# A change to a kernel

A Trainium2 kernel in raw Bass. Each change is traced through the code before it is run; then its result is given, and at the end why.

## The inputs

From the reference program:

~~~python
kernel_name = 'mk_decoder_postln_d1_seqx_r4_54f300'
~~~

The reference program's inputs, by name, type and shape:

~~~text
x: float32 [1, 2048, 256]
ctx_1024: float32 [1, 1601, 256]
L0_attn_wq: float32 [256, 256]
L0_attn_bq: float32 [256]
L0_attn_wk: float32 [256, 256]
L0_attn_bk: float32 [256]
L0_attn_wv: float32 [256, 256]
L0_attn_bv: float32 [256]
L0_attn_wo: float32 [256, 256]
L0_attn_bo: float32 [256]
L0_xattn_learnable_matrix: float32 [256, 256]
L0_ffn_shared_w1: float32 [1024, 256]
L0_ffn_shared_w2: float32 [256, 1024]
L0_ffn_experts_w1: float32 [8, 1024, 256]
L0_ffn_experts_w2: float32 [8, 256, 1024]
L0_ffn_gate_w: float32 [8, 256]
~~~

## The kernel

This version passes the check below. Parts that the changes do not touch are left out, as marked.

~~~python
import numpy as np
import concourse.bass as bass
from concourse import mybir
from contextlib import ExitStack
S = 2048
D = 256
H = 16
DH = D // H
CTX = 1601
HID = 1024
NE = 8
P = 128
DC = D // P
NT = S // P
QB = 512
NQ = S // QB
TPQ = QB // P
HC = HID // P
CT = (CTX + P - 1) // P
CLAST = CTX - (CT - 1) * P
EPS = 1e-5
NX = NE + 1
WE = 2 * DC * HID
WU = NX * WE // H
TB = 2
TW = TB * P
FULL = 2 * S // TW
HALVES = NE - 1
HALF_STEPS = (HALVES + TB - 1) // TB
COLUMNS = 2 * S // P
# ... lines 31 to 36 stand in the diff
MROW = SLOTS * DH
MAX_ROWS = (MROW, GROUP + MROW)
MAX_DMAS = 16 * len(MAX_ROWS)
NSTACK = 4
QUADS = [(qb, 4 * k) for qb in range(NQ) for k in range(qb + 1)]
NQUAD = len(QUADS)
def cut_pieces():
    whole, share = [], {1: [], 2: []}
    for t in range(NT):
        for c in range(0, (t + 1) * P, QB):
            w = min(QB, (t + 1) * P - c)
            if w // P in share:
                share[w // P].append((t, c, w))
# ... lines 50 to 55 left out
PIECES = cut_pieces()
WIDTH = [sum(w for _, _, w in piece) for piece in PIECES]
NPIECE = len(PIECES)
VW = 32
LAST_QUAD = [max(s for s, (b, _) in enumerate(QUADS) if b == qb) for qb in range(NQ)]
STACK_DMAS = 16 * 2 * 2 * SLOTS
NRING = 3
SCORE_TILES = ((0, 1), (2, 3))
DIAGONAL_TILES = ((0, 3), (1, 2))
EARLY_QUADS = tuple(range(6, NQUAD))
PLACES = (("", "wd", ""), ("ww", "w", "nw"), ("", "ww", ""), ("dw", "w", "w"), ("", "ww", "Fwp"),
          ("", "wn", ""), ("ww", "d", ""), ("ww", "n", "w"), ("qMT", "wd", "nw"), ("", "ww", "wp"))
OTHERS = {"M": ("max", 1), "F": ("fold", -1), "T": ("turn", -1)}
# ... lines 69 to 82 left out
EARLY_PIECES = [x for s in EARLY_QUADS for place in DEALT[s] for x in place if x not in OTHERS]
def ring_of(h):
    def entry(s, x):
        kind, ahead = OTHERS[x] if x in OTHERS else ("piece", 2 if s in EARLY_QUADS else 1)
        return (kind, h + ahead, 0 if x in OTHERS else x)
    return [[[y for y in (entry(s, x) for x in place) if 0 <= y[1] < H] for place in places] for s, places in enumerate(DEALT)]
RING = [ring_of(h) for h in range(H)]
RING_END = [("fold", H - 1, 0), ("turn", H - 1, 0)]
ENTRIES = [x for quads in RING for places in quads for place in places for x in place] + RING_END
ENTRY_AT = {x: e for e, x in enumerate(ENTRIES)}
TAKEN = [sum(x[0] != "fold" for x in ENTRIES[0:e + 1]) for e in range(len(ENTRIES))]
FOLDS = [sum(x[0] == "fold" for x in ENTRIES[0:e + 1]) for e in range(len(ENTRIES))]
# ... lines 95 to 100 stand in the diff
    return 0 if group == part else 1
def form_piece(nc, bank, qstack, kstack, ident16, hide_keys, slot, n, group):
    at = 0
    for t, c, w in PIECES[n]:
        diagonal = c + w == (t + 1) * P
        rows = group_rows(group, MROW)
        mm = nc.tensor.matmul(bank[:, at:at + w], qstack[rows, slot, t * P:(t + 1) * P],
                              kstack[rows, slot, c:c + w], start=True, stop=not diagonal)
        at += w
        if diagonal:
            rows = group_rows(group, GROUP)
            for part, (a, b) in enumerate(((0, P), (GROUP, P))):
                copy = hide_half(group, part)
                mm = nc.tensor.matmul(bank[:, at - P + a:at - P + b], ident16[rows, copy], hide_keys[rows, copy, a:b],
                                      start=False, stop=part == 1)
    return mm
def reduce_piece(nc, X, ALU, bank, partial, n):
    found = partial[:].rearrange("p t b -> p (t b)")
    places = [t * NQ + c // QB for t, c, _ in PIECES[n]]
    step = places[1] - places[0] if len(places) > 1 else 1
    assert places == list(range(places[0], places[-1] + 1, step))
    return nc.vector.tensor_reduce(out=found[:, places[0]:places[-1] + 1:step],
                                   in_=bank[:, 0:WIDTH[n]].rearrange("p (k w) -> p k w", k=len(places)), axis=X, op=ALU.max)
def load_stack(sp, qstack, kstack, q_split, k_split, h, slot, signal):
    for group in range(2):
        for s in range(SLOTS):
# ... lines 127 to 132 stand in the diff
    ACT = mybir.ActivationFunctionType
    X = mybir.AxisListType.X
    q_split = nc.dram_tensor("q_split", (2, D, S), f16).ap()
    k_split = nc.dram_tensor("k_split", (2, D, S), f16).ap()
    w_split_d = nc.dram_tensor("w_split_d", (2, P, NX * WE), f16).ap()
    rows_d = nc.dram_tensor("rows_d", (S, D), f32).ap()
    by_token = nc.dram_tensor("by_token", (2 * S + NCOL * P, D), f32).ap()
    whole = ExitStack()
    with whole:
        def keep(name, shape, dt):
            return whole.enter_context(nc.sbuf_tensor(name, shape, dt))
        res = keep("res", [P, NT, D], f32)
        mats = keep("mats", [P, 2 * DC * D], f32)
        wo_split = mats[:, 0:DC * D].bitcast(f16).rearrange("p (s c n) -> p s c n", s=2, c=DC)
        xm = mats[:, DC * D:].rearrange("p (c n) -> p c n", c=DC)
        gate_split = keep("gate_split", [P, 2, DC, NE], f16)
        ident32 = keep("ident32", [P, P], f32)
        eps_col = keep("eps_col", [P, 1], f32)
        with ExitStack() as two:
            attn = two.enter_context(nc.sbuf_tensor("attn", [P, NT, DH + D], f32))
            with ExitStack() as three:
                bo_rows = three.enter_context(nc.sbuf_tensor("bo_rows", [P, D], f32))
                values = three.enter_context(nc.sbuf_tensor("values", [P, H, NT, VW], f32))
                qstack = three.enter_context(nc.sbuf_tensor("qstack", [P, NSTACK, S], f16))
                kstack = three.enter_context(nc.sbuf_tensor("kstack", [P, NSTACK, S], f16))
                ident16 = three.enter_context(nc.sbuf_tensor("ident16", [P, 2, P], bf16))
                hide_keys = three.enter_context(nc.sbuf_tensor("hide_keys", [P, 2, P], bf16))
                partial = three.enter_context(nc.sbuf_tensor("partial", [P, NT, NQ], f32))
                neg_max = three.enter_context(nc.sbuf_tensor("neg_max", [P, NT], f32))
                max_row = three.enter_context(nc.sbuf_tensor("max_row", [NT, P], f16))
                hide_queries = three.enter_context(nc.sbuf_tensor("hide_queries", [P, 2, P], bf16))
                zeros16 = three.enter_context(nc.sbuf_tensor("zeros16", [P, P], bf16))
                ones16 = three.enter_context(nc.sbuf_tensor("ones16", [P, QB], bf16))
                fold = three.enter_context(nc.sbuf_tensor("fold", [P, VW], f32))
                w_scale = three.enter_context(nc.sbuf_tensor("w_scale", [P, 1], f32))
                stack_in = [three.enter_context(nc.semaphore(f"stack_in{n}")) for n in range(NSTACK)]
                max_in = three.enter_context(nc.semaphore("max_in"))
# ... lines 170 to 173 left out
                attend(nc, f32, f16, bf16, ALU, ACT, X, q_split, k_split, w_all, w_split_d, res, bo_rows, ident32,
                       attn, values, qstack, kstack, ident16, hide_keys, partial, neg_max, max_row,
                       hide_queries, zeros16, ones16, fold, w_scale, stack_in, max_in)
            weights = two.enter_context(nc.sbuf_tensor("weights", [P, 2, NX * WE], f16))
            finish(nc, f32, f16, u32, ALU, ACT, X, res, attn, mats, wo_split, xm, gate_split, ident32, eps_col, w_split_d,
                   weights, rows_d, by_token, out)
def project(nc, f32, f16, ALU, ACT, x, xT, ctx_n, ctxT, wq, wk, wv, wo, b_qk, bv, bo, lm, gT,
            q_split, k_split, res, wo_split, xm, gate_split, bo_rows, ident32, eps_col,
            attn, values, qstack, kstack, ident16, hide_keys, partial, X, neg_max, max_row,
            hide_queries, zeros16, ones16, fold, w_scale, stack_in, max_in):
    es = ExitStack()
    with es:
        def sb(name, shape, dt):
# ... lines 187 to 224 stand in the diff
            for n, w in enumerate((wq, wk)):
                sp.dma_start(w_in[:, n], w.rearrange("(c p) n -> p c n", p=P)).then_inc(qk_w_in, 16)
            for q in range(NQ):
                cols = slice(q * QB, (q + 1) * QB)
# ... lines 229 to 305 stand in the diff
                nc.gpsimd.dma_start(kstack[row:row + 1, :, :].rearrange("o n s -> o (n s)"), ones_row[:]).then_inc(stacks_set, 16)
            nc.gpsimd.affine_select(out=ident16[:, 0], in_=ident16[:, 0], compare_op=ALU.not_equal, fill=1.0,
                                    base=0, pattern=[[-1, P]], channel_multiplier=1).then_inc(pool_done, 1)
            nc.gpsimd.affine_select(out=hide_keys[:, 0], in_=hide_keys[:, 0], compare_op=ALU.is_ge, fill=NEG,
                                    base=0, pattern=[[-1, P]], channel_multiplier=1).then_inc(pool_done, 1)
            nc.gpsimd.affine_select(out=ident32[:], in_=ident32[:], compare_op=ALU.not_equal, fill=1.0,
                                    base=0, pattern=[[-1, P]], channel_multiplier=1).then_inc(pool_done, 1)
# ... lines 313 to 319 stand in the diff
            nc.gpsimd.memset(ones16[:], 1.0).then_inc(pool_done, 1)
            nc.gpsimd.memset(w_scale[:], WSCALE).then_inc(pool_done, 1)
            nc.gpsimd.memset(fold[:], 0.0).then_inc(fold_set, 1)
            for r in range(P // VW):
                pool.wait_ge(fold_set, 1 + r)
                nc.gpsimd.affine_select(out=fold[:], in_=fold[:], compare_op=ALU.not_equal, fill=1.0,
# ... lines 326 to 449 stand in the diff
    es = ExitStack()
    with es:
        def sb(name, shape, dt):
            return es.enter_context(nc.sbuf_tensor(name, shape, dt))
        def sem(name):
            return es.enter_context(nc.semaphore(name))
        probs = sb("probs", [P, 2, TPQ * QB], f32)
        acc_sb = sb("acc_sb", [P, 2, NQ, QB], f32)
        folded = sb("folded", [P, QB], f32)
        inv = sb("inv", [P, 2, TPQ, NQ, 1], f32)
        w_in = sb("a_w_in", [P, 2, WU], f32)
        w_out = sb("a_w_out", [P, 2, 2, WU], f16)
        scores = [es.enter_context(nc.psum_tensor(f"scores{i}", [P, 2 * QB], f32)) for i in range(2)]
        ring = [es.enter_context(nc.psum_tensor(f"ring{i}", [P, QB], f32)) for i in range(NRING)]
        acc = es.enter_context(nc.psum_tensor("acc", [P, QB], f32))
        scores_ready, exp_done = sem("scores_ready"), sem("exp_done")
        ring_ready, ring_done, fold_copied = sem("ring_ready"), sem("ring_done"), sem("fold_copied")
        max_found = sem("max_found")
        pv_done, acc_copied = sem("pv_done"), sem("acc_copied")
        inv_ready = sem("inv_ready")
        w_loaded = [sem(f"w_loaded{n}") for n in range(2)]
        w_stored = [sem(f"w_stored{n}") for n in range(2)]
        w_scaled, w_hi, w_lo, biased = sem("w_scaled"), sem("w_hi"), sem("w_lo"), sem("biased")
        def wait_taken(engine, e):
            if ENTRIES[e][0] == "fold":
                engine.wait_ge(fold_copied, FOLDS[e])
            else:
                engine.wait_ge(ring_done, TAKEN[e])
# ... lines 478 to 490 left out
        def _(sp):
            def load_weights(h):
                if h >= 2:
                    sp.wait_ge(w_lo, h - 1)
                sp.dma_start(w_in[:, h % 2], w_all[:, h * WU:(h + 1) * WU]).then_inc(w_loaded[h % 2], 16)
            for h in range(2):
                load_weights(h)
            for h in range(H):
                if h + 1 < H:
                    sp.wait_ge(ring_done, TAKEN[ENTRY_AT["max", h + 1, 0]])
                    for row in MAX_ROWS:
                        sp.dma_start(qstack[row:row + 1, (h + 1) % NSTACK, :], max_row[:, :]).then_inc(max_in, 16)
# ... lines 503 to 513 left out
        def _(pool):
            for h in range(H):
# ... lines 516 to 518 left out
                nc.gpsimd.tensor_tensor(w_in[:, h % 2], w_in[:, h % 2], w_scale[:].broadcast_to([P, WU]),
                                        ALU.mult).then_inc(w_scaled, 1)
                pool.wait_ge(w_scaled, h + 1)
                nc.gpsimd.tensor_copy(w_out[:, h % 2, 0], w_in[:, h % 2]).then_inc(w_hi, 1)
                pool.wait_ge(w_hi, h + 1)
                nc.gpsimd.tensor_tensor(w_out[:, h % 2, 1], w_in[:, h % 2], w_out[:, h % 2, 0],
                                        ALU.subtract).then_inc(w_lo, 1)
                if h == 1:
                    for g in range(NQ):
                        tiles = slice(g * TPQ, (g + 1) * TPQ)
                        nc.gpsimd.tensor_tensor(res[:, tiles], res[:, tiles],
                                                bo_rows[:].rearrange("p (o d) -> p o d", o=1).broadcast_to([P, TPQ, D]),
                                                ALU.add).then_inc(biased, 1)
            pool.wait_ge(biased, NQ)
        @block.scalar
        def _(act):
            def exps(h, s):
                quad = h * NQUAD + s
                for half in range(2):
                    first, w = span(s, half)
                    act.wait_ge(scores_ready, 2 * (2 * quad + half + 1))
                    if half == 0 and quad >= 2:
# ... lines 541 to 547 stand in the diff
            def copy_folded(h):
                e = ENTRY_AT["fold", h, 0]
                act.wait_ge(ring_ready, e + 1)
                if h > 0:
                    act.wait_ge(ring_ready, ENTRY_AT["turn", h - 1, 0] + 1)
                nc.scalar.activation(folded[:], ring[e % NRING][:], ACT.Copy).then_inc(fold_copied, 1)
            for h in range(H):
                for s in range(NQUAD):
                    exps(h, s)
                    if s == 0 and h > 0:
                        copy_acc(h - 1, NQ - 1)
                    for qb in range(NQ - 1):
# ... lines 560 to 566 left out
        def _(pe):
            def scores_half(h, s, half):
                qb, k0 = QUADS[s]
                quad, slot = h * NQUAD + s, h % NSTACK
                if quad >= 1:
                    pe.wait_ge(exp_done, 2 * (quad - 1) + half + 1)
                diagonal = k0 == qb * TPQ
                for group, (j, at, w) in enumerate(halves_of(s)[half]):
                    kt = k0 + j
                    used = group_rows(group, MROW + 1)
                    mm = nc.tensor.matmul(scores[half][:, at:at + w], kstack[used, slot, kt * P:(kt + 1) * P],
                                          qstack[used, slot, (qb + 1) * QB - w:(qb + 1) * QB],
                                          start=True, stop=not diagonal)
                    if not diagonal:
                        mm.then_inc(scores_ready, 1)
                if diagonal:
                    for part, b in enumerate((GROUP, P)):
                        for group, (j, at, w) in enumerate(halves_of(s)[half]):
                            copy, used = hide_half(group, part), group_rows(group, GROUP)
                            mm = nc.tensor.matmul(scores[half][:, at:at + b], ident16[used, copy],
                                                  hide_queries[used, copy, 0:b], start=False, stop=part == 1)
                            if part == 1:
                                mm.then_inc(scores_ready, 1)
            def weigh(h, s):
                qb, k0 = QUADS[s]
                pe.wait_ge(exp_done, 2 * (h * NQUAD + s) + 2)
# ... lines 593 to 602 left out
                mm.then_inc(pv_done, 1)
# ... lines 604 to 615 left out
            def through_ring(items):
                for item in items:
# ... lines 618 to 620 left out
                    if e >= NRING:
                        wait_taken(pe, e - NRING)
                    if kind == "piece":
                        group = given.index(min(given))
                        given[group] += WIDTH[n]
                        mm = form_piece(nc, bank, qstack, kstack, ident16, hide_keys, g % NSTACK, n, group)
                    elif kind == "max":
                        pe.wait_ge(max_found, g)
                        mm = nc.tensor.transpose(bank[0:NT, 0:P], neg_max[:], ident32[:])
                    elif kind == "fold":
                        mm = fold_sums(bank, g)
                    else:
                        mm = turn_sums(bank, g)
                    mm.then_inc(ring_ready, 1)
            for h in range(H):
                pe.wait_ge(max_in, h * MAX_DMAS + MAX_DMAS)
                for s in range(NQUAD):
                    ahead = h + (2 if s in EARLY_QUADS else 1)
                    if ahead < H and s in (0, EARLY_QUADS[0]):
                        pe.wait_ge(stack_in[ahead % NSTACK], (ahead // NSTACK + 1) * STACK_DMAS)
# ... lines 641 to 650 left out
        def _(dve):
            def normalise(bank, h):
                turned = bank[:].rearrange("p (t b v) -> p t b v", t=TPQ, b=NQ)
                tiles = attn[:].rearrange("p (b t) d -> p t b d", t=TPQ)
                nc.vector.reciprocal(inv[:, h % 2], turned[:, :, :, DH:DH + 1]).then_inc(inv_ready, 1)
                dve.wait_ge(inv_ready, h + 1)
                nc.vector.tensor_tensor(tiles[:, :, :, (h + 1) * DH:(h + 2) * DH], turned[:, :, :, 0:DH],
                                        inv[:, h % 2].broadcast_to([P, TPQ, NQ, DH]), ALU.mult).then_inc(ring_done, 1)
            for e, (kind, g, n) in enumerate(ENTRIES):
                bank = ring[e % NRING]
                if kind == "fold":
                    continue
                dve.wait_ge(ring_ready, e + 1)
                if kind == "piece":
                    reduce_piece(nc, X, ALU, bank, partial, n).then_inc(ring_done, 1)
                    if e == LAST_PIECE[g]:
                        dve.wait_ge(ring_done, TAKEN[e])
                        nc.vector.tensor_reduce(out=neg_max[:], in_=partial[:], axis=X, op=ALU.max,
                                                negate=True).then_inc(max_found, 1)
# ... lines 670 to 676 stand in the diff
    if not isinstance(address, int):
        engine.to_reg(address)
def finish(nc, f32, f16, u32, ALU, ACT, X, res, attn, mats, wo_split, xm, gate_split, ident32, eps_col, w_split_d,
           weights, rows_d, by_token, out):
    es = ExitStack()
    with es:
        def sb(name, shape, dt):
            return es.enter_context(nc.sbuf_tensor(name, shape, dt))
        def sem(name):
            return es.enter_context(nc.semaphore(name))
        HEAD = 4
        R0, H0 = HEAD, HEAD + FULL
# ... lines 689 to 694 left out
        NG = 4
# ... lines 696 to 714 left out
        XR, YR = 2 * TB * D * 2, 3 * TB * D * 2
# ... lines 716 to 718 left out
        at = XR // 2
# ... lines 720 to 732 left out
        at = COLUMNS * NE + FULL * NE + 2 * NE * FULL
# ... lines 734 to 740 left out
        before = sb("before", [P, P], f32)
# ... lines 742 to 776 left out
        tps = [es.enter_context(nc.psum_tensor(f"turned{i}", [P, DC, QB], f32)) for i in range(2)]
        ops = [es.enter_context(nc.psum_tensor(f"ops{i}", [P, TPQ, D], f32)) for i in range(2)]
# ... lines 779 to 786 left out
        shared_in, routed_in = sem("shared_in"), sem("routed_in")
        turned, hi_done, lo_done = sem("turned"), sem("hi_done"), sem("lo_done")
        product, added, stats_done, aggr_done = sem("product"), sem("added"), sem("stats_done"), sem("aggr_done")
        sd_done, rstd_done, shift_done, ln_done = sem("sd_done"), sem("rstd_done"), sem("shift_done"), sem("ln_done")
# ... lines 791 to 797 left out
        f_turned, x_hi, x_lo = sem("f_turned"), sem("x_hi"), sem("x_lo")
# ... lines 799 to 947 left out
            def first_half_x(n, parity):
                w = groups(n) * P
                act.wait_ge(f_turned, n + 1)
                if not isinstance(n, int) or n >= 2:
                    act.wait_ge(h_ready, n * NB - NB)
                nc.scalar.activation(xT[:, parity, 0, :, 0:w], f_tps[parity][:, :, 0:w], ACT.Copy).then_inc(x_hi, 1)
# ... lines 954 to 1305 left out
            def second_half_x(n, parity):
                w = groups(n) * P
                dve.wait_ge(x_hi, n + 1)
                nc.vector.tensor_tensor(xT[:, parity, 1, :, 0:w], f_tps[parity][:, :, 0:w], xT[:, parity, 0, :, 0:w],
                                        ALU.subtract).then_inc(x_lo, 1)
# ... lines 1311 to 1427 left out
~~~

## The check

Each version is built for the chip and then run in the instruction-level simulator with its race detector on. The run must end, and the outputs must be finite and agree with the reference within bounds. A version can fail by a data race, a semaphore race, a deadlock, NaN or inf, wrong values, a read of memory that it has not written, or a refusal by the build. The simulator fills memory that was never written with NaN and refuses most reads of bytes that still belong to an earlier tile.

## Change 1, to the kernel above

~~~diff
--- before.py
+++ after.py
@@ -31,6 +31,7 @@
 NCOL = COLUMNS + NE
 NEG = -1.0e30
 WSCALE = 256.0
+QK_SCALE = DH ** -0.5
 Q_HALF, K_HALF = (0, 0, 1), (0, 1, 0)
 SLOTS = len(Q_HALF)
 GROUP = P // 2
@@ -95,6 +96,7 @@
 LAST_PIECE = {g: e for e, (kind, g, _) in enumerate(ENTRIES) if kind == "piece"}
 VFIRST = NT - 5
 FIRST_PIECES = [*range(NPIECE), *EARLY_PIECES]
+FIRST_STACK = 4 * NQ - 4
 def group_rows(group, rows):
     return slice(group * GROUP, group * GROUP + rows)
 def hide_half(group, part):
@@ -127,6 +129,13 @@
             at = group * GROUP + s * DH
             for dst, src, half in ((qstack, q_split, Q_HALF[s]), (kstack, k_split, K_HALF[s])):
                 sp.dma_start(dst[at:at + DH, slot, :], src[half, bass.ds(h * DH, DH), :]).then_inc(signal, 16)
+def load_first_stack(queue, stack, qk16, what, h, signal):
+    for group in range(2):
+        for s in range(SLOTS):
+            at = group * GROUP + s * DH
+            queue.dma_start(stack[at:at + DH, h, :], qk16[h * DH:(h + 1) * DH, 0, what, (Q_HALF, K_HALF)[what][s], :]).then_inc(signal, 16)
+def pieces_behind(kind, n):
+    return {"qk": max(0, min(n - FIRST_STACK, 2)), "v": 1, "t": 2 if n % 3 == 0 and n < CT - 1 else 1, "m": n % 2}[kind]
 def decoder_layer(nc, x, xT, ctx_n, ctxT, wq, wk, wv, wo, b_qk, bv, bo, lm, w_all, gT, out):
     f32, f16, bf16, u32 = mybir.dt.float32, mybir.dt.float16, mybir.dt.bfloat16, mybir.dt.uint32
     ALU = mybir.AluOpType
@@ -187,38 +196,40 @@
             return es.enter_context(nc.sbuf_tensor(name, shape, dt))
         def sem(name):
             return es.enter_context(nc.semaphore(name))
-        xT_sb = sb("xT_sb", [P, DC, S], f32)
+        xT_sb = attn[:].rearrange("p t d -> p (t d)")[:, 0:DC * S].rearrange("p (c n) -> p c n", c=DC)
         x_split = sb("x_split", [P, 2, DC, S], f16)
+        t_act = x_split[:].rearrange("p a c n -> p (a c n)").bitcast(f32)[:, 0:CT * D].rearrange("p (t d) -> p t d", d=D)
         w_in = sb("w_in", [P, 4, DC, D], f32)
         w_split = sb("w_split", [P, 3, 2, DC, D], f16)
         g_in = sb("g_in", [P, DC, NE], f32)
         lm_sb = sb("lm_sb", [P, DC, D], f32)
         ctxT_sb = sb("ctxT_sb", [P, DC, CTX], f32)
         ctx_sb = sb("ctx_sb", [P, CT, D], f32)
-        t_act = sb("t_act", [P, CT, D], f32)
         b_cols = sb("b_cols", [P, 2, DC], f32)
         ones_row = sb("ones_row", [P, NSTACK * S // P], f16)
-        bq_scaled = sb("bq_scaled", [P, DC], f32)
         bv_rows = sb("bv_rows", [P, D], f32)
-        qk32 = sb("qk32", [P, 2, QB], f32)
-        qk16 = sb("qk16", [P, 4, 2, QB], f16)
-        proj = [es.enter_context(nc.psum_tensor(f"proj{i}", [P, QB], f32)) for i in range(2)]
-        vps = [es.enter_context(nc.psum_tensor(f"vps{i}", [P, D], f32)) for i in range(2)]
-        tps = [es.enter_context(nc.psum_tensor(f"tps{i}", [P, D], f32)) for i in range(2)]
-        mps = es.enter_context(nc.psum_tensor("mps", [P, DC, D], f32))
+        qk16 = sb("qk16", [P, DC, 2, 2, S], f16)
+        qk_ps = [es.enter_context(nc.psum_tensor(f"qk_ps{i}", [P, QB], f32)) for i in range(3)]
+        piece_ps = [es.enter_context(nc.psum_tensor(f"piece_ps{i}", [P, QB], f32)) for i in range(NRING)]
+        vt_ps = [es.enter_context(nc.psum_tensor(f"vt_ps{i}", [P, QB], f32)) for i in range(2)]
+        mps = qk_ps[0][:].rearrange("p (c n) -> p c n", c=DC)
         xT_in = [sem(f"xT_in{q}") for q in range(NQ)]
-        qk_w_in, vo_w_in, small_in, ctx_in, res_in = sem("qk_w_in"), sem("vo_w_in"), sem("small_in"), sem("ctx_in"), sem("res_in")
+        qk_w_in, vo_w_in, qk_bias_in, small_in = sem("qk_w_in"), sem("vo_w_in"), sem("qk_bias_in"), sem("small_in")
+        ctx_in, res_in, qk_stored = sem("ctx_in"), sem("res_in"), sem("qk_stored")
         piece_ready, piece_done = sem("piece_ready"), sem("piece_done")
         first_max_found, first_max_turned, first_max_row = sem("first_max_found"), sem("first_max_turned"), sem("first_max_row")
         fold_set = sem("fold_set")
-        pool_zeroed, pool_done, stacks_set, swapped = sem("pool_zeroed"), sem("pool_done"), sem("stacks_set"), sem("swapped")
-        hi_done, split_done = sem("hi_done"), sem("split_done")
-        qk_ready, qk_copied, qk_hi, qk_lo = sem("qk_ready"), sem("qk_copied"), sem("qk_hi"), sem("qk_lo")
-        qk_stored = [sem(f"qk_stored{n}") for n in range(4)]
-        bias_scaled = sem("bias_scaled")
-        v_ready, v_done = sem("v_ready"), sem("v_done")
+        pool_zeroed, pool_done, stacks_set = sem("pool_zeroed"), sem("pool_done"), sem("stacks_set")
+        swapped, queries_swapped = sem("swapped"), sem("queries_swapped")
+        qk_w_hi, qk_w_lo, x_hi, x_lo, vo_hi, vo_lo = sem("qk_w_hi"), sem("qk_w_lo"), sem("x_hi"), sem("x_lo"), sem("vo_hi"), sem("vo_lo")
+        qk_ready, qk_hi, qk_lo = sem("qk_ready"), sem("qk_hi"), sem("qk_lo")
+        v_ready, v_copied, v_done = sem("v_ready"), sem("v_copied"), sem("v_done")
         t_ready, t_done, m_ready, m_copied = sem("t_ready"), sem("t_done"), sem("m_ready"), sem("m_copied")
-        OTHERS = 4 * (NQ - 1) + 1
+        NG = 4 * NQ
+        NG0 = NG // DC
+        OTHERS = NG0 + 3
+        def group_of(g):
+            return g // NG0, g % NG0 // 2, g % 2
         block = es.enter_context(nc.Block())
         @block.sync
         def _(sp):
@@ -229,77 +240,83 @@
                 sp.dma_start(xT_sb[:, :, cols], xT[:, cols].rearrange("(c p) n -> p c n", p=P)).then_inc(xT_in[q], 16)
             for n, w in enumerate((wv, wo)):
                 sp.dma_start(w_in[:, 2 + n], w.rearrange("(c p) n -> p c n", p=P)).then_inc(vo_w_in, 16)
-            for q in range(NQ):
-                for n in range(4):
-                    sp.wait_ge(qk_lo, 4 * q + n + 1)
-                    what, c = n // 2, n % 2
-                    for half in range(2):
-                        sp.dma_start((q_split, k_split)[what][half, c * P:(c + 1) * P, q * QB:(q + 1) * QB],
-                                     qk16[:, n, half, :]).then_inc(qk_stored[n], 16)
-                if q < DC:
-                    sp.dma_start(ctxT_sb[:, q, :], ctxT[q * P:(q + 1) * P, :]).then_inc(ctx_in, 16)
-                if q == 1:
-                    sp.dma_start(lm_sb[:], lm.rearrange("(c p) n -> p c n", p=P)).then_inc(ctx_in, 16)
-            for n in range(4):
-                sp.wait_ge(qk_stored[n], 16 * 2 * NQ)
-            load_stack(sp, qstack, kstack, q_split, k_split, 0, 0, stack_in[0])
+            sp.dma_start(g_in[:], gT.rearrange("(c p) n -> p c n", p=P)).then_inc(small_in, 16)
+            sp.dma_start(bo_rows[:], bo.partition_broadcast(P)).then_inc(small_in, 16)
+            sp.dma_start(bv_rows[:], bv.partition_broadcast(P)).then_inc(small_in, 16)
+            for c in range(DC):
+                sp.dma_start(ctxT_sb[:, c, :], ctxT[c * P:(c + 1) * P, :]).then_inc(ctx_in, 16)
+            sp.dma_start(lm_sb[:], lm.rearrange("(c p) n -> p c n", p=P)).then_inc(ctx_in, 16)
             sp.dma_start(ctx_sb[:, 0:CT - 1, :], ctx_n[0:(CT - 1) * P, :].rearrange("(t p) d -> p t d", p=P)).then_inc(ctx_in, 16)
             sp.dma_start(ctx_sb[0:CLAST, CT - 1, :], ctx_n[(CT - 1) * P:CTX, :]).then_inc(ctx_in, 16)
+            sp.wait_ge(qk_lo, NG0)
+            load_first_stack(sp, qstack, qk16, 0, 0, stack_in[0])
+            for what, stack in enumerate((qstack, kstack)):
+                load_first_stack(sp, stack, qk16, what, 1, stack_in[1])
             sp.dma_start(res[:], x.rearrange("(t p) d -> p t d", p=P)).then_inc(res_in, 16)
-            for h in range(1, NSTACK):
-                load_stack(sp, qstack, kstack, q_split, k_split, h, h, stack_in[h])
+            for h in range(2, NSTACK):
+                for what, stack in enumerate((qstack, kstack)):
+                    load_first_stack(sp, stack, qk16, what, h, stack_in[h])
+            sp.wait_ge(qk_lo, NG)
+            for c in range(DC):
+                for what, split in enumerate((q_split, k_split)):
+                    sp.dma_start(split[:, c * P:(c + 1) * P, :].rearrange("a p n -> p a n"), qk16[:, c, what]).then_inc(qk_stored, 16)
             sp.wait_ge(first_max_row, 1)
             for row in MAX_ROWS:
                 sp.dma_start(qstack[row:row + 1, 0, :], max_row[:, :]).then_inc(max_in, 16)
             sp.wait_ge(res_in, 16)
+            sp.wait_ge(qk_stored, 16 * 2 * DC)
         @block.scalar
         def _(act):
-            nc.scalar.dma_start(b_cols[:], b_qk).then_inc(small_in, 16)
-            nc.scalar.dma_start(g_in[:], gT.rearrange("(c p) n -> p c n", p=P)).then_inc(small_in, 16)
-            nc.scalar.dma_start(bo_rows[:], bo.partition_broadcast(P)).then_inc(small_in, 16)
-            nc.scalar.dma_start(bv_rows[:], bv.partition_broadcast(P)).then_inc(small_in, 16)
+            nc.scalar.dma_start(b_cols[:], b_qk).then_inc(qk_bias_in, 16)
             act.wait_ge(qk_w_in, 16 * 2)
-            nc.scalar.activation(w_split[:, 0:2, 0], w_in[:, 0:2], ACT.Copy).then_inc(hi_done, 1)
+            nc.scalar.activation(w_split[:, 0:2, 0], w_in[:, 0:2], ACT.Copy).then_inc(qk_w_hi, 1)
             def first_half_x(q):
                 cols = slice(q * QB, (q + 1) * QB)
                 act.wait_ge(xT_in[q], 16)
-                nc.scalar.activation(x_split[:, 0, :, cols], xT_sb[:, :, cols], ACT.Copy).then_inc(hi_done, 1)
+                nc.scalar.activation(x_split[:, 0, :, cols], xT_sb[:, :, cols], ACT.Copy).then_inc(x_hi, 1)
             first_half_x(0)
-            act.wait_ge(small_in, 16 * 4)
-            nc.scalar.activation(bq_scaled[:], b_cols[:, 0], ACT.Copy, scale=0.25).then_inc(bias_scaled, 1)
-            act.wait_ge(bias_scaled, 1)
-            for g in range(4 * NQ):
-                if g % 4 == 0 and g // 4 + 1 < NQ:
-                    first_half_x(g // 4 + 1)
+            act.wait_ge(qk_bias_in, 16)
+            for g in range(NG):
+                c, q, what = group_of(g)
+                if c == 0 and what == 0 and q + 1 < NQ:
+                    first_half_x(q + 1)
+                act.wait_ge(qk_ready, g + 1)
+                nc.scalar.activation(qk16[:, c, what, 0, q * QB:(q + 1) * QB], qk_ps[g % 3][:], ACT.Identity,
+                                     bias=b_cols[:, what, c:c + 1]).then_inc(qk_hi, 1)
+                if g == NG0 + 1:
+                    act.wait_ge(qk_lo, NG0)
+                    load_first_stack(nc.scalar, kstack, qk16, 1, 0, stack_in[0])
                 if g == OTHERS:
                     act.wait_ge(vo_w_in, 16 * 2)
-                    nc.scalar.activation(w_split[:, 2, 0], w_in[:, 2], ACT.Copy).then_inc(hi_done, 1)
-                    nc.scalar.activation(wo_split[:, 0], w_in[:, 3], ACT.Copy).then_inc(hi_done, 1)
-                    nc.scalar.activation(gate_split[:, 0], g_in[:], ACT.Copy).then_inc(hi_done, 1)
-                what, c = (g % 4) // 2, g % 2
-                act.wait_ge(qk_ready, g + 1)
-                if g >= 2:
-                    act.wait_ge(qk_lo, g - 1)
-                nc.scalar.activation(qk32[:, g % 2], proj[g % 2][:], ACT.Identity,
-                                     bias=bq_scaled[:, c:c + 1] if what == 0 else b_cols[:, 1, c:c + 1],
-                                     scale=DH ** -0.5 if what == 0 else 1.0).then_inc(qk_copied, 1)
+                    act.wait_ge(small_in, 16 * 3)
+                    nc.scalar.activation(w_split[:, 2, 0], w_in[:, 2], ACT.Copy).then_inc(vo_hi, 1)
+                    nc.scalar.activation(wo_split[:, 0], w_in[:, 3], ACT.Copy).then_inc(vo_hi, 1)
+                    nc.scalar.activation(gate_split[:, 0], g_in[:], ACT.Copy).then_inc(vo_hi, 1)
+            act.wait_ge(pool_zeroed, 6)
+            act.wait_ge(pool_done, 6)
+            for t in range(NT):
+                act.wait_ge(v_ready, t + 1)
+                nc.scalar.activation(values[:, :, t, 0:DH], vt_ps[t % 2][:, 0:D].rearrange("p (h d) -> p h d", d=DH),
+                                     ACT.Copy).then_inc(v_copied, 1)
             for t in range(CT):
                 n = P if t < CT - 1 else CLAST
                 act.wait_ge(t_ready, t + 1)
-                nc.scalar.activation(t_act[0:n, t], tps[t % 2][0:n], ACT.Gelu).then_inc(t_done, 1)
+                nc.scalar.activation(t_act[0:n, t], vt_ps[t % 2][0:n, 0:D], ACT.Gelu).then_inc(t_done, 1)
+            act.wait_ge(m_ready, 1)
+            nc.scalar.activation(xm, mps, ACT.Copy).then_inc(m_copied, 1)
         @block.gpsimd
         def _(pool):
-            def swap_halves(matrix):
+            def swap_halves(matrix, signal):
                 for to in range(2):
                     nc.gpsimd.dma_start(matrix[to * GROUP:(to + 1) * GROUP, 1, :],
-                                        matrix[(1 - to) * GROUP:(2 - to) * GROUP, 0, :]).then_inc(swapped, 16)
+                                        matrix[(1 - to) * GROUP:(2 - to) * GROUP, 0, :]).then_inc(signal, 16)
             nc.gpsimd.memset(ident32[:], 0.0).then_inc(pool_zeroed, 1)
             nc.gpsimd.memset(eps_col[:], EPS).then_inc(pool_done, 1)
             nc.gpsimd.memset(values[:, :, :, DH:VW], 0.0).then_inc(pool_zeroed, 1)
             nc.gpsimd.memset(ident16[:, 0], 0.0).then_inc(pool_zeroed, 1)
             nc.gpsimd.memset(hide_keys[:, 0], 0.0).then_inc(pool_zeroed, 1)
             nc.gpsimd.memset(hide_queries[:, 0], 0.0).then_inc(pool_zeroed, 1)
-            nc.gpsimd.memset(ones_row[:], 1.0).then_inc(pool_zeroed, 1)
+            nc.gpsimd.memset(ones_row[:], 1.0 / QK_SCALE).then_inc(pool_zeroed, 1)
             nc.gpsimd.memset(partial[:], NEG * 10.0).then_inc(pool_done, 1)
             pool.wait_ge(pool_zeroed, 6)
             for row in MAX_ROWS:
@@ -313,7 +330,7 @@
             nc.gpsimd.memset(values[:, :, :, DH:DH + 1], 1.0).then_inc(pool_done, 1)
             pool.wait_ge(pool_done, 6)
             for matrix in (ident16, hide_keys):
-                swap_halves(matrix)
+                swap_halves(matrix, swapped)
             nc.gpsimd.affine_select(out=hide_queries[:, 0], in_=hide_queries[:, 0], compare_op=ALU.is_ge, fill=NEG,
                                     base=0, pattern=[[1, P]], channel_multiplier=-1).then_inc(pool_done, 1)
             nc.gpsimd.memset(zeros16[:], 0.0).then_inc(pool_done, 1)
@@ -326,124 +343,139 @@
                                         base=-VW * r, pattern=[[-1, VW]], channel_multiplier=1).then_inc(fold_set, 1)
             pool.wait_ge(fold_set, 1 + P // VW)
             pool.wait_ge(pool_done, 10)
-            swap_halves(hide_queries)
-            pool.wait_ge(swapped, 16 * 2 * 3)
+            swap_halves(hide_queries, queries_swapped)
+            pool.wait_ge(small_in, 16 * 3)
+            for t in range(NT):
+                pool.wait_ge(v_copied, t + 1)
+                nc.gpsimd.tensor_tensor(values[:, :, t, 0:DH], values[:, :, t, 0:DH], bv_rows[:].rearrange("p (h d) -> p h d", d=DH),
+                                        ALU.add).then_inc(v_done, 1)
+            pool.wait_ge(v_done, NT)
+            pool.wait_ge(swapped, 16 * 2 * 2)
+            pool.wait_ge(queries_swapped, 16 * 2)
             pool.wait_ge(stacks_set, 16 * len(MAX_ROWS))
         @block.vector
         def _(dve):
-            def second_half(lo, hi, whole_, n):
-                dve.wait_ge(hi_done, n)
-                nc.vector.tensor_tensor(lo, whole_, hi, ALU.subtract).then_inc(split_done, 1)
             def second_half_x(q):
                 cols = slice(q * QB, (q + 1) * QB)
-                second_half(x_split[:, 1, :, cols], x_split[:, 0, :, cols], xT_sb[:, :, cols], 2 + q)
-            second_half(w_split[:, 0:2, 1], w_split[:, 0:2, 0], w_in[:, 0:2], 1)
+                dve.wait_ge(x_hi, q + 1)
+                nc.vector.tensor_tensor(x_split[:, 1, :, cols], xT_sb[:, :, cols], x_split[:, 0, :, cols], ALU.subtract).then_inc(x_lo, 1)
+            taken = 0
+            def take_pieces(count):
+                nonlocal taken
+                for _ in range(count):
+                    m = taken
+                    dve.wait_ge(piece_ready, m + 1)
+                    if m == 0:
+                        dve.wait_ge(pool_done, 6)
+                    if m == NPIECE:
+                        dve.wait_ge(first_max_found, 1)
+                    reduce_piece(nc, X, ALU, piece_ps[m % NRING], partial, FIRST_PIECES[m]).then_inc(piece_done, 1)
+                    taken += 1
+                    if taken == NPIECE:
+                        dve.wait_ge(piece_done, NPIECE)
+                        nc.vector.tensor_reduce(out=neg_max[:], in_=partial[:], axis=X, op=ALU.max, negate=True).then_inc(first_max_found, 1)
+                    if taken == NPIECE + 2:
+                        dve.wait_ge(first_max_turned, 1)
+                        nc.vector.tensor_scalar(max_row[:], qk_ps[1][0:NT, 0:P], QK_SCALE, None, ALU.mult).then_inc(first_max_row, 1)
+            dve.wait_ge(qk_w_hi, 1)
+            nc.vector.tensor_tensor(w_split[:, 0:2, 1], w_in[:, 0:2], w_split[:, 0:2, 0], ALU.subtract).then_inc(qk_w_lo, 1)
             second_half_x(0)
-            for g in range(4 * NQ):
-                if g % 4 == 1 and g // 4 + 1 < NQ:
-                    second_half_x(g // 4 + 1)
+            for g in range(NG):
+                c, q, what = group_of(g)
+                if c == 0 and what == 1 and q + 1 < NQ:
+                    second_half_x(q + 1)
                 if g == OTHERS + 1:
-                    second_half(w_split[:, 2, 1], w_split[:, 2, 0], w_in[:, 2], 2 + NQ)
-                dve.wait_ge(qk_copied, g + 1)
-                if g >= 4:
-                    dve.wait_ge(qk_stored[g % 4], 32 * (g // 4))
-                nc.vector.tensor_copy(qk16[:, g % 4, 0], qk32[:, g % 2]).then_inc(qk_hi, 1)
+                    dve.wait_ge(vo_hi, 3)
+                    nc.vector.tensor_tensor(w_split[:, 2, 1], w_in[:, 2], w_split[:, 2, 0], ALU.subtract).then_inc(vo_lo, 1)
+                if g == 0:
+                    dve.wait_ge(qk_bias_in, 16)
                 dve.wait_ge(qk_hi, g + 1)
-                nc.vector.tensor_tensor(qk16[:, g % 4, 1], qk32[:, g % 2], qk16[:, g % 4, 0],
-                                        ALU.subtract).then_inc(qk_lo, 1)
-            second_half(wo_split[:, 1], wo_split[:, 0], w_in[:, 3], 3 + NQ)
-            second_half(gate_split[:, 1], gate_split[:, 0], g_in[:], 4 + NQ)
-            def take_piece(m):
-                dve.wait_ge(piece_ready, m + 1)
-                reduce_piece(nc, X, ALU, proj[m % 2], partial, FIRST_PIECES[m]).then_inc(piece_done, 1)
+                cols = slice(q * QB, (q + 1) * QB)
+                nc.vector.scalar_tensor_tensor(out=qk16[:, c, what, 1, cols], in0=qk_ps[g % 3][:], scalar=b_cols[:, what, c:c + 1],
+                                               in1=qk16[:, c, what, 0, cols], op0=ALU.add, op1=ALU.subtract).then_inc(qk_lo, 1)
+                take_pieces(pieces_behind("qk", g))
             for t in range(NT):
-                dve.wait_ge(v_ready, t + 1)
-                nc.vector.tensor_tensor(values[:, :, t, 0:DH], vps[t % 2][:].rearrange("p (h d) -> p h d", d=DH),
-                                        bv_rows[:].rearrange("p (h d) -> p h d", d=DH), ALU.add).then_inc(v_done, 1)
-                if t >= VFIRST:
-                    take_piece(t - VFIRST)
-            for n in range(NT - VFIRST, NPIECE):
-                take_piece(n)
-            dve.wait_ge(piece_done, NPIECE)
-            nc.vector.tensor_reduce(out=neg_max[:], in_=partial[:], axis=X, op=ALU.max, negate=True).then_inc(first_max_found, 1)
-            dve.wait_ge(first_max_turned, 1)
-            nc.vector.tensor_copy(max_row[:], tps[0][0:NT, 0:P]).then_inc(first_max_row, 1)
-            dve.wait_ge(first_max_found, 1)
-            for n in range(NPIECE, len(FIRST_PIECES)):
-                take_piece(n)
-            dve.wait_ge(m_ready, 1)
-            nc.vector.tensor_copy(xm, mps[:]).then_inc(m_copied, 1)
+                take_pieces(pieces_behind("v", t))
+            nc.vector.tensor_tensor(wo_split[:, 1], w_in[:, 3], wo_split[:, 0], ALU.subtract).then_inc(vo_lo, 1)
+            nc.vector.tensor_tensor(gate_split[:, 1], g_in[:], gate_split[:, 0], ALU.subtract).then_inc(vo_lo, 1)
+            for t in range(CT):
+                take_pieces(pieces_behind("t", t))
+            for n in range(DC * CT):
+                take_pieces(pieces_behind("m", n))
+            assert taken == len(FIRST_PIECES)
         @block.tensor
         def _(pe):
-            products = [(0, 0), (0, 1), (1, 0)]
-            for g in range(4 * NQ):
-                q, what, c = g // 4, (g % 4) // 2, g % 2
-                pe.wait_ge(split_done, 2 + q)
-                if g >= 2:
-                    pe.wait_ge(qk_copied, g - 1)
+            formed = 0
+            def form_pieces(count):
+                nonlocal formed
+                for _ in range(count):
+                    slot = formed // NPIECE
+                    if formed == 0:
+                        pe.wait_ge(pool_done, 6)
+                        pe.wait_ge(swapped, 16 * 2 * 2)
+                    if formed % NPIECE == 0:
+                        pe.wait_ge(stack_in[slot], STACK_DMAS)
+                    if formed >= NRING:
+                        pe.wait_ge(piece_done, formed - NRING + 1)
+                    form_piece(nc, piece_ps[formed % NRING], qstack, kstack, ident16, hide_keys, slot,
+                               FIRST_PIECES[formed], formed % 2).then_inc(piece_ready, 1)
+                    formed += 1
+                    if formed == NPIECE + 2:
+                        pe.wait_ge(first_max_found, 1)
+                        nc.tensor.transpose(qk_ps[1][0:NT, 0:P], neg_max[:], ident32[:]).then_inc(first_max_turned, 1)
+            for g in range(NG):
+                c, q, what = group_of(g)
+                if g == 0:
+                    pe.wait_ge(qk_w_hi, 1)
+                pe.wait_ge(x_hi, q + 1)
+                if g >= 3:
+                    pe.wait_ge(qk_lo, g - 2)
                 n = 0
-                for k in range(DC):
-                    for a, b in products:
-                        mm = nc.tensor.matmul(proj[g % 2][:], w_split[:, what, a, k, c * P:(c + 1) * P],
+                for a, b in ((0, 0), (1, 0), (0, 1)):
+                    if g == 0 and a == 1:
+                        pe.wait_ge(qk_w_lo, 1)
+                    if b == 1:
+                        pe.wait_ge(x_lo, q + 1)
+                    for k in range(DC):
+                        mm = nc.tensor.matmul(qk_ps[g % 3][:], w_split[:, what, a, k, c * P:(c + 1) * P],
                                               x_split[:, b, k, q * QB:(q + 1) * QB], start=(n == 0), stop=(n == 5))
                         n += 1
                 mm.then_inc(qk_ready, 1)
-            pe.wait_ge(split_done, 2 + NQ)
-            early = 0
-            def next_piece():
-                nonlocal early
-                if early < len(FIRST_PIECES):
-                    slot = early // NPIECE
-                    if early == NPIECE:
-                        pe.wait_ge(stack_in[1], STACK_DMAS)
-                    if early == 0:
-                        pe.wait_ge(stack_in[0], STACK_DMAS)
-                        pe.wait_ge(pool_done, 6)
-                        pe.wait_ge(swapped, 16 * 2 * 3)
-                    if early < 2:
-                        pe.wait_ge(qk_copied, 4 * NQ)
-                    else:
-                        pe.wait_ge(piece_done, early - 1)
-                    form_piece(nc, proj[early % 2], qstack, kstack, ident16, hide_keys, slot,
-                               FIRST_PIECES[early], early % 2).then_inc(piece_ready, 1)
-                    early += 1
+                form_pieces(pieces_behind("qk", g))
+            pe.wait_ge(vo_lo, 1)
             for t in range(NT):
                 if t >= 2:
-                    pe.wait_ge(v_done, t - 1)
+                    pe.wait_ge(v_copied, t - 1)
                 n = 0
                 for k in range(DC):
-                    for a, b in products:
-                        mm = nc.tensor.matmul(vps[t % 2][:], x_split[:, a, k, t * P:(t + 1) * P],
+                    for a, b in ((0, 0), (0, 1), (1, 0)):
+                        mm = nc.tensor.matmul(vt_ps[t % 2][:, 0:D], x_split[:, a, k, t * P:(t + 1) * P],
                                               w_split[:, 2, b, k], start=(n == 0), stop=(n == 5))
                         n += 1
                 mm.then_inc(v_ready, 1)
-                if t >= VFIRST:
-                    next_piece()
+                form_pieces(pieces_behind("v", t))
             pe.wait_ge(ctx_in, 16 * 5)
             for t in range(CT):
                 n = P if t < CT - 1 else CLAST
-                if t >= 2:
+                if t < 2:
+                    pe.wait_ge(v_copied, NT - 1 + t)
+                else:
                     pe.wait_ge(t_done, t - 1)
                 for k in range(DC):
-                    mm = nc.tensor.matmul(tps[t % 2][0:n], ctxT_sb[:, k, t * P:t * P + n], lm_sb[:, k],
+                    mm = nc.tensor.matmul(vt_ps[t % 2][0:n, 0:D], ctxT_sb[:, k, t * P:t * P + n], lm_sb[:, k],
                                           start=(k == 0), stop=(k == DC - 1))
                 mm.then_inc(t_ready, 1)
-                next_piece()
-            turn_at = NPIECE - early + 2
-            assert turn_at < DC * CT
+                form_pieces(pieces_behind("t", t))
+            pe.wait_ge(qk_lo, NG)
             for c in range(DC):
                 for t in range(CT):
                     n = P if t < CT - 1 else CLAST
                     pe.wait_ge(t_done, t + 1)
                     mm = nc.tensor.matmul(mps[:, c], t_act[0:n, t, c * P:(c + 1) * P], ctx_sb[0:n, t],
                                           start=(t == 0), stop=(t == CT - 1))
-                    if c * CT + t == turn_at:
-                        pe.wait_ge(first_max_found, 1)
-                        nc.tensor.transpose(tps[0][0:NT, 0:P], neg_max[:], ident32[:]).then_inc(first_max_turned, 1)
-                    next_piece()
-            mm.then_inc(m_ready, 1)
-            while early < len(FIRST_PIECES):
-                next_piece()
+                    if (c, t) == (DC - 1, CT - 1):
+                        mm.then_inc(m_ready, 1)
+                    form_pieces(pieces_behind("m", c * CT + t))
 def attend(nc, f32, f16, bf16, ALU, ACT, X, q_split, k_split, w_all, w_split_d, res, bo_rows, ident32, attn, values,
            qstack, kstack, ident16, hide_keys, partial, neg_max, max_row, hide_queries, zeros16, ones16, fold, w_scale,
            stack_in, max_in):
@@ -541,7 +573,7 @@
                         act.wait_ge(pv_done, quad - 1)
                     at = half * 2 * QB + first
                     nc.scalar.activation(probs[:, s % 2, at:at + w], scores[half][:, first:first + w],
-                                         ACT.Exp).then_inc(exp_done, 1)
+                                         ACT.Exp, scale=QK_SCALE).then_inc(exp_done, 1)
             def copy_acc(h, qb):
                 act.wait_ge(pv_done, h * NQUAD + LAST_QUAD[qb] + 1)
                 nc.scalar.activation(acc_sb[:, h % 2, qb], acc[:], ACT.Copy).then_inc(acc_copied, 1)
@@ -670,7 +702,7 @@
                         dve.wait_ge(max_found, g)
                 elif kind == "max":
                     dve.wait_ge(max_in, g * MAX_DMAS)
-                    nc.vector.tensor_copy(max_row[:], bank[0:NT, 0:P]).then_inc(ring_done, 1)
+                    nc.vector.tensor_scalar(max_row[:], bank[0:NT, 0:P], QK_SCALE, None, ALU.mult).then_inc(ring_done, 1)
                 else:
                     normalise(bank, g)
 def address_first(engine, address):
~~~

### Trace

1. The diff, hunk by hunk.
- Constants: `QK_SCALE` = 0.25, `FIRST_STACK` = 12.
- Helpers: `load_first_stack` (SBUF to SBUF, from `qk16`) and `pieces_behind`.
- Allocations: `xT_sb` becomes a view of `attn`, `t_act` a view of `x_split`. `qk32` and `bq_scaled` go. `qk16` grows to [P, 2, 2, 2, 2048] f16. PSUM becomes three `qk_ps`, three `piece_ps`, two `vt_ps`, with `mps` a view of `qk_ps[0]`. Semaphores are renamed and split.
- SP: stacks 0 to 3 load from `qk16`; q_split and k_split are stored later.
- ACT: biased hi half, V copies, `xm` copy, kstack load for head 0.
- Pool: ones row 4.0, bias add on `values`, `queries_swapped`.
- DVE: lo half by `scalar_tensor_tensor`, piece reductions, scaled `max_row`.
- PE: new order and piece schedule.
- attend: Exp with `scale=QK_SCALE`, scaled `max_row`.

2. Views and space. `attn` holds 16*272 = 4352 floats and `xT_sb` needs 4096. `x_split` holds 4096 floats and `t_act` needs 13*256 = 3328. Project's SBUF changes by +32768 - 8192 - 4096 - 13312 - 16384 - 8 bytes, so it shrinks. PSUM uses 3+3+2 = 8 banks.

3. Does `t_act` overwrite a live `x_split`? ACT writes it after `t_ready`, which PE raises after its V matmuls; the Trainium skill's TensorE page says matmuls complete in program order. DVE's reads of `x_split[:, 0]` precede `x_lo`, which PE waited for. Closed by `act.wait_ge(t_ready, t + 1)`.

4. QK groups. g = 0 to 7 give c = 0 and g = 8 to 15 give c = 1. Bank g%3 is rewritten after `pe.wait_ge(qk_lo, g - 2)`: for g = 3 that is one, so group 0 is finished. DVE waits `qk_hi` g+1, so ACT and DVE never read one bank together. The `scalar_tensor_tensor` has one PSUM tensor input and an SBUF [P,1] scalar, covered by `qk_bias_in`. At g = 6 x needs `x_hi` 4, and ACT issues `first_half_x(3)` at g = 4. No cycle.

5. Piece schedule. 28 full pieces, four of width 384, and 128- and 256-wide remainders filling one and two banks suggest NPIECE = 35. The lines that pack them are left out, but `PLACES` also holds 35 piece letters, 16 of them in quads 6 to 9. FIRST_PIECES is therefore 51. The schedule gives qk 0+1+2+2 = 5, V 16, t 13+4 = 17, m 13: total 51, which satisfies the assert. PE and DVE use the same counts.

6. First maximum. After t = 9 the count is 35 and DVE writes `neg_max`. At t = 11 it is 37; PE waits `first_max_found`, already produced at 35, and turns into `qk_ps[1]`. Its last earlier user is g = 13, read by DVE long before. DVE then waits `first_max_turned`. Piece 36 needed only `piece_done` 34. No deadlock.

7. `mps` in `qk_ps[0]`: last user g = 15, closed by `pe.wait_ge(qk_lo, NG)`. Groups c = 0 and c = 1 run one after the other, so the second start clears bits without losing finished data. `vt_ps` passes from V to ctx: t = 0 waits `v_copied` 15 (tile 14, bank 0), t = 1 waits 16. Closed.

8. Arithmetic. Q is now unscaled. The row term is 4.0 * f16(0.25 * -max), and Exp applies 0.25, so the exponent is 0.25*(qk - max) up to the former rounding. Masked entries stay near -2.5e29. Closed.

9. Pool and V. `values[..., 0:DH]` is disjoint from the memsets. ACT writes it, Pool adds `bv_rows` after `small_in` 48 and `v_copied` t+1, and finally waits `v_done` 16. `swapped` reaches 64 from the two matrices; the queries have their own semaphore. Closed.

10. Stack counts. Each stack takes 2*3 DMAs, 96; q and k together make 192 = STACK_DMAS. Sources for heads 0 to 3 are partitions 0 to 63 of c = 0, complete at `qk_lo` 8. The ACT load of head 0's kstack waits for the same. Closed.

11. How long is `qk16` read? It belongs to project's `es`, unlike DRAM q_split, which fed these loads before. PE waits `stack_in[slot]` with slot = formed // 35, which is 0 or 1 only. SP issues heads 2 and 3 and ends with `first_max_row`, `res_in` and `qk_stored`. No printed line in project waits `stack_in[2]` or `stack_in[3]`. Those 24 DMAs read `qk16` partitions 32 to 63.

12. What takes those bytes next? Relative to a common base, tensors before `qk16` take 16384+8192+6144+64+2048+12808+13312+16+128+1024 = 60120 bytes, so `qk16` runs from 60120 to 92888. In attend, probs 16384, acc_sb 16384, folded 2048, inv 128 and w_in 18432 put `w_out` at 53376 to 71808. Small padding does not undo this overlap. Pool's `w_out[:, 0, 1]` covers 57984 to 62592, over the q hi half, on all partitions.

13. Is that write ordered after the loads? Pool follows `w_loaded`, issued by SP after `qk_stored`. The first printed wait on `stack_in[2]` is PE's at h = 0, s = 6; it does not hold Pool at h = 0. Lines 516 to 518, left out, open Pool's loop; a guard there cannot be seen.

14. Could `qk_stored` stand in? The skill's DMA page says a completion increment is strongly ordered after earlier writes of the same SDMA engine, and both shapes (16 and 128 partitions) spread over 16 engines. On silicon that covers these loads. The same page says completion is not FIFO per issuing engine, and that the author's ordering is the DMA's own completion semaphore. The kernel's own style fits a check that takes no order within a queue: `xT_in` has one semaphore per quarter on one queue, and `w_loaded` one per parity. Under that reading, read of `qk16` and write of `w_out` are unordered.

15. Weighing. Compute order, PSUM banks, counts and arithmetic close. The only open place is the unwaited reads of `qk16` by the loads of heads 2 and 3 against attend's reuse, chiefly `w_out`. Values would probably come out right, since the loads are early; a race detector that trusts only completion semaphores would report it. The forecast is a data race, with real doubt because `qk_stored` on the same queue might be accepted as ordering.

Verdict before the run: it fails with a data race (chance of passing: 40 in 100).

### Result

The version passed the check. It also gave the right result on a Trainium2 chip.

## Why change 1 passed

A near version failed with a semaphore race:

~~~text
SemaphoreRace: PE (I-619) waits for semaphore $125 swapped >= 64, which can be met by Pool (I-266) (incremented it to 16), Pool (I-267) (incremented it to 32), Pool (I-268) (incremented it to 48), Pool (I-269) (incremented it to 64) and also by Pool (I-268) (incremented it to 48), Pool (I-269) (incremented it to 64), Pool (I-295) (incremented it to 80), Pool (I-296) (incremented it to 96): on hardware the wait may pass after either.
~~~

From that version to this one:

~~~diff
--- before.py
+++ after.py
@@ -220,5 +220,6 @@
         first_max_found, first_max_turned, first_max_row = sem("first_max_found"), sem("first_max_turned"), sem("first_max_row")
         fold_set = sem("fold_set")
-        pool_zeroed, pool_done, stacks_set, swapped = sem("pool_zeroed"), sem("pool_done"), sem("stacks_set"), sem("swapped")
+        pool_zeroed, pool_done, stacks_set = sem("pool_zeroed"), sem("pool_done"), sem("stacks_set")
+        swapped, queries_swapped = sem("swapped"), sem("queries_swapped")
         qk_w_hi, qk_w_lo, x_hi, x_lo, vo_hi, vo_lo = sem("qk_w_hi"), sem("qk_w_lo"), sem("x_hi"), sem("x_lo"), sem("vo_hi"), sem("vo_lo")
         qk_ready, qk_hi, qk_lo = sem("qk_ready"), sem("qk_hi"), sem("qk_lo")
@@ -306,8 +307,8 @@
         @block.gpsimd
         def _(pool):
-            def swap_halves(matrix):
+            def swap_halves(matrix, signal):
                 for to in range(2):
                     nc.gpsimd.dma_start(matrix[to * GROUP:(to + 1) * GROUP, 1, :],
-                                        matrix[(1 - to) * GROUP:(2 - to) * GROUP, 0, :]).then_inc(swapped, 16)
+                                        matrix[(1 - to) * GROUP:(2 - to) * GROUP, 0, :]).then_inc(signal, 16)
             nc.gpsimd.memset(ident32[:], 0.0).then_inc(pool_zeroed, 1)
             nc.gpsimd.memset(eps_col[:], EPS).then_inc(pool_done, 1)
@@ -330,5 +331,5 @@
             pool.wait_ge(pool_done, 6)
             for matrix in (ident16, hide_keys):
-                swap_halves(matrix)
+                swap_halves(matrix, swapped)
             nc.gpsimd.affine_select(out=hide_queries[:, 0], in_=hide_queries[:, 0], compare_op=ALU.is_ge, fill=NEG,
                                     base=0, pattern=[[1, P]], channel_multiplier=-1).then_inc(pool_done, 1)
@@ -343,5 +344,5 @@
             pool.wait_ge(fold_set, 1 + P // VW)
             pool.wait_ge(pool_done, 10)
-            swap_halves(hide_queries)
+            swap_halves(hide_queries, queries_swapped)
             pool.wait_ge(small_in, 16 * 3)
             for t in range(NT):
@@ -350,5 +351,6 @@
                                         ALU.add).then_inc(v_done, 1)
             pool.wait_ge(v_done, NT)
-            pool.wait_ge(swapped, 16 * 2 * 3)
+            pool.wait_ge(swapped, 16 * 2 * 2)
+            pool.wait_ge(queries_swapped, 16 * 2)
             pool.wait_ge(stacks_set, 16 * len(MAX_ROWS))
         @block.vector
~~~

The easiest place to break was PE's wait before its first piece, `pe.wait_ge(swapped, 16 * 2 * 2)`. The change lowers that wait from `16 * 2 * 3`, because the first pieces read `ident16` and `hide_keys` but not `hide_queries`.

In the near version `swap_halves(hide_queries)` still incremented `swapped`. Six DMAs of 16 then fed one semaphore to 96, and 64 could be met by Pool I-266 to I-269, or by I-268, I-269, I-295 and I-296. The second set leaves out I-266 and I-267, likely the two `ident16` swaps, which Pool issues first. PE could then read an `ident16` copy that had not landed.

Here `swap_halves(hide_queries, queries_swapped)` takes those two increments elsewhere. `swapped` gets exactly four, total 64, so a wait for 64 needs all of them. The rule is in the message, and the Trainium skill's DMA page supports it: DMAs in flight that share a semaphore can fill each other's count. The kernel before the change waited for the full 96, which left no alternative set.

`hide_queries` is still awaited by Pool's `pool.wait_ge(queries_swapped, 16 * 2)` at the end of its stream. The run passed in the simulator and gave the right result on a chip.

The trace in hindsight. Steps 14 and 15 went wrong; the facts of steps 11 to 13 stand in the printed code. Steps 14 and 15 took the missing wait on `stack_in[2]` and `stack_in[3]` as an unordered reuse of `qk16`. Step 14 found the ordering and then set it aside by guessing the checker's rule from the kernel's style. The printed code has SP issue the loads of heads 2 and 3, then the `qk_stored` stores, then `sp.wait_ge(qk_stored, 16 * 2 * DC)`. By the skill's DMA page, within one queue of one engine a completed later descriptor guarantees that an earlier one has finished reading. Step 14 itself has both shapes on 16 engines, so the full count covers the earlier loads' reads of `qk16`. The pass agrees, but does not show which edge the checker used. `xT_in` per quarter shows nothing against it, since those waits are for partial progress.

Step 9 reached the deciding place: "`swapped` reaches 64 from the two matrices; the queries have their own semaphore." That is correct, but it gave no reason why a shared count would fail, and step 15 did not rank it as a risk.

To carry over. When a change lowers a wait from a shared DMA semaphore's full total to a partial one, check whether DMAs on that semaphore that are ordered neither after the wait nor after the increments it counts could supply the count, and if so give them their own semaphore.
